# A change to a kernel

A Trainium2 kernel in Tile for eight cores. Each change is traced through the code before it is run; then its result is given, and at the end why.

## The inputs

From the reference program:

~~~python
kernel_name = 'mk_adj_resnorm_d2_adj_64_8d294f'
def setup_float32(seed: int = 0):
    np.random.seed(seed)
    _w = jnp.asarray
    def _rec_inputs():
        import jax
        import jax.numpy as jnp
        _gk = jax.random.key(0)
        x = -0.006082 + 1.001 * jax.random.normal(jax.random.fold_in(_gk, 1), (128, 128, 64), jnp.float32)
        _a = jax.random.bernoulli(jax.random.fold_in(_gk, 2), 0.03125, (128, 128, 128))
        _a = jnp.logical_or(_a, jnp.swapaxes(_a, -1, -2))
        _a = jnp.logical_or(_a, jnp.eye(128, dtype=bool))
        _af = _a.astype(jnp.float32)
        _af = _af * jax.random.uniform(jax.random.fold_in(_gk, 3), (128, 128, 128), jnp.float32, 0.05, 4.42607)
        adj = _af
        return x, adj
    x, adj = _rec_inputs()
    def _L0_gnn_setup():
        import jax, jax.numpy as jnp
        import numpy as np
        key = jax.random.key(0)
        ks = jax.random.split(key, 6)
        B, N, F, H, O = (2, 512, 64, 192, 64)
        x = jax.random.normal(ks[0], (B, N, F), dtype=jnp.float32)
        adj = jax.random.normal(ks[1], (B, N, N), dtype=jnp.float32)
        W1 = jax.random.normal(ks[2], (2 * F, H), dtype=jnp.float32) * (1.0 / np.sqrt(2 * F))
        b1 = jax.random.normal(ks[3], (H,), dtype=jnp.float32) * 0.02
        W2 = jax.random.normal(ks[4], (H, O), dtype=jnp.float32) * (1.0 / np.sqrt(H))
        b2 = jax.random.normal(ks[5], (O,), dtype=jnp.float32) * 0.02
        return {'x': x, 'adj': adj, 'W1': W1, 'b1': b1, 'W2': W2, 'b2': b2}
    _L0_gnn_all = _L0_gnn_setup()
    _L0_gnn_in = {k: v for k, v in _L0_gnn_all.items() if k in ('W1', 'b1', 'W2', 'b2', )}
    del _L0_gnn_all
    def _L1_gnn_setup():
        import jax, jax.numpy as jnp
        import numpy as np
        key = jax.random.key(0)
        ks = jax.random.split(key, 8)
        B, N, D, H, O = (4, 4096, 64, 128, 64)
        feat = jax.random.normal(ks[0], (B, N, D), dtype=jnp.float32)
        adj = jax.random.uniform(ks[1], (B, N, N), dtype=jnp.float32)
        def lin(k, fan_in, fan_out):
            k1, k2 = jax.random.split(k)
            bound = 1.0 / np.sqrt(fan_in)
            W = jax.random.uniform(k1, (fan_in, fan_out), minval=-bound, maxval=bound, dtype=jnp.float32)
            b = jax.random.uniform(k2, (fan_out,), minval=-bound, maxval=bound, dtype=jnp.float32)
            return (W, b)
        W1, b1 = lin(ks[2], D, H)
        W2, b2 = lin(ks[3], H, H)
        W3, b3 = lin(ks[4], H, O)
        return {'feat': feat, 'adj': adj, 'W1': W1, 'b1': b1, 'W2': W2, 'b2': b2, 'W3': W3, 'b3': b3}
    _L1_gnn_all = _L1_gnn_setup()
    _L1_gnn_in = {k: v for k, v in _L1_gnn_all.items() if k in ('W1', 'b1', 'W2', 'b2', 'W3', 'b3', )}
    del _L1_gnn_all
    return {
        "x": x,
        "adj": adj,
        "L0_gnn_W1": _L0_gnn_in["W1"],
        "L0_gnn_b1": _L0_gnn_in["b1"],
        "L0_gnn_W2": _L0_gnn_in["W2"],
        "L0_gnn_b2": _L0_gnn_in["b2"],
        "L1_gnn_W1": _L1_gnn_in["W1"],
        "L1_gnn_b1": _L1_gnn_in["b1"],
        "L1_gnn_W2": _L1_gnn_in["W2"],
        "L1_gnn_b2": _L1_gnn_in["b2"],
        "L1_gnn_W3": _L1_gnn_in["W3"],
        "L1_gnn_b3": _L1_gnn_in["b3"],
    }
def setup_inputs():
    return {k: jnp.asarray(v).astype(jnp.bfloat16) for k, v in setup_float32(0).items()}
~~~

## The kernel

This version passes the check below.

~~~python
import numpy as np
import ml_dtypes
from contextlib import ExitStack
from concourse import mybir
import concourse.bass as bass
from concourse.libnrt import PhysicalAddress, get_dma_mask_from_physical
from concourse.libnrt_rust import logical_to_physical_core_id
BF = mybir.dt.bfloat16
F32 = mybir.dt.float32
OP = mybir.AluOpType
ACTF = mybir.ActivationFunctionType
ENG = mybir.EngineType
NB = 16
N = 128
F = 64
H = 192
EPS = 1e-5
BIG = 8192.0
BLOCKS = [
    [(1, 128, 0, 0, 0, 0), (2, 128, 0, 0, 0, 0), (3, 128, 0, 0, 0, 0), (4, 128, 0, 0, 0, 0)],
    [(5, 128, 24, 4, 25, 2), (6, 128, 23, 4, 26, 2), (7, 126, 22, 4, 0, 0), (10, 82, 19, 6, 0, 0)],
    [(8, 114, 21, 4, 0, 0), (9, 100, 20, 6, 0, 0), (11, 64, 18, 8, 0, 0), (12, 48, 17, 10, 0, 0),
     (13, 36, 16, 14, 0, 0), (14, 26, 15, 18, 0, 0)],
]
VL = 18
VR = 2
EXT = VL + N + VR
BANKW = [sum(m + l + r for (_, m, _, l, _, r) in blk) for blk in BLOCKS]
BANKO = [0, BANKW[0], BANKW[0] + BANKW[1]]
E = sum(BANKW)
NMAX = 4
def _blocks():
    res = []
    for bi, blk in enumerate(BLOCKS):
        off = 0
        for (d, m, dl, l, dr, r) in blk:
            res.append((bi, off, d, m, dl, l, dr, r))
            off += m + l + r
    return res
ALL = _blocks()
def _cnt():
    c = np.zeros(N, np.float32)
    for (_, _, d, m, dl, l, dr, r) in ALL:
        c[:m] += 1
        c[:l] += 1
        c[:r] += 1
    return c
def input_shard_spec():
    C = ("core_a", "core_b", "hbm")
    return {"x": (C, None, None), "adj": (C, None, None)}
def kernel(tc, ins, outs):
    nc = tc.nc
    x, adj, out = ins["x"], ins["adj"], outs[0]
    V, S, PE, G = nc.vector, nc.scalar, nc.tensor, nc.gpsimd
    ii = np.arange(N)
    ident = np.eye(N)
    up = np.triu(np.ones((N, N)), 1) - BIG * np.eye(N)
    tcmp = np.where(ii[:, None] < ii[None, :], 0.5, -0.5)
    ones = np.ones((N, N))
    iext = np.concatenate([np.arange(VL)[::-1], np.arange(N), np.arange(VR)])
    iext = np.repeat(iext[None, :], N, 0)
    sel = np.zeros((N, N))
    selb = np.zeros((N, N))
    for p in range(N):
        sel[p % 64, p] = 1
        sel[64 + p % 64, p] = 1
        selb[64 + p % 64, p] = -1
    cen = np.kron(np.eye(2), np.eye(F) - np.ones((F, F)) / F)
    cb = np.concatenate([ones, -ones, tcmp, up, iext, ident, cen, sel, selb], 1).astype(ml_dtypes.bfloat16)
    NCB = cb.shape[1]
    cb_d = nc.inline_tensor(cb, name="cb")
    cf_d = nc.inline_tensor(np.stack([ii, np.full(N, BIG + 1), _cnt(), np.full(N, -0.5)], 1).astype(np.float32), name="cf")
    with ExitStack() as st:
        cp = st.enter_context(tc.sbuf_pool(name="const", bufs=1))
        big = st.enter_context(tc.sbuf_pool(name="big", bufs=1))
        wk = st.enter_context(tc.sbuf_pool(name="wk", bufs=2))
        rp = st.enter_context(tc.sbuf_pool(name="rp", bufs=6))
        zp = st.enter_context(tc.psum_pool(name="zp", bufs=5))
        pp = st.enter_context(tc.psum_pool(name="pp", bufs=2))
        yp = st.enter_context(tc.psum_pool(name="yp", bufs=1))
        adjT = big.tile([N, NB, N], BF, name="adjT")
        xz = big.tile([N, NB // 2, 2, 2, F], BF, name="xz")
        cbt = cp.tile([N, NCB], BF, name="cbt")
        cft = cp.tile([N, 4], F32, name="cft")
        w1t = cp.tile([N, H], BF, name="w1t")
        def load_adjT(g):
            nc.sync.dma_start_transpose(
                out=adjT[:, 4 * g:4 * g + 4, :].rearrange("p b j -> p (b j)"),
                in_=adj[4 * g:4 * g + 4].rearrange("b j k -> (b j) k"))
        WA = cp.tile([N, 3, N], BF, name="WA")
        WB = cp.tile([N, 2 * H + 2 * F], BF, name="WB")
        W2A = cp.tile([N, F], BF, name="W2A")
        W2B = cp.tile([N, N], BF, name="W2B")
        b1c = cp.tile([N, 2], BF, name="b1c")
        b2b = cp.tile([N, F], BF, name="b2b")
        G1z = cp.tile([N, 2, N], BF, name="G1z")
        G2 = cp.tile([N, N], BF, name="G2")
        G3 = cp.tile([N, F], BF, name="G3")
        gb = cp.tile([N, 2], BF, name="gb")
        g3b = cp.tile([N, F], BF, name="g3b")
        w2 = ins["L0_gnn_W2"]
        b1 = ins["L0_gnn_b1"]
        C0 = 4 * N + EXT
        G.memset(WA[:], 0.0)
        G.memset(WB[:], 0.0)
        G.memset(W2B[:], 0.0)
        G.memset(G1z[:], 0.0)
        V.memset(xz[:, :, 0, 1, :], 0.0)
        V.memset(xz[:, :, 1, 0, :], 0.0)
        xv = x.rearrange("(p h) j f -> h j p f", h=2)
        xtv = x.rearrange("(p h) j f -> h p j f", h=2)
        load_adjT(0)
        nc.scalar.dma_start(out=cbt[:, 0:C0], in_=cb_d[:, 0:C0])
        nc.sync.dma_start(out=w1t[:], in_=ins["L0_gnn_W1"][:, :])
        nc.scalar.dma_start(out=cbt[:, C0:], in_=cb_d[:, C0:])
        nc.scalar.dma_start(out=cft[:], in_=cf_d[:, :])
        for h in range(2):
            nc.sync.dma_start(out=xz[:, :, h, h, :], in_=xv[h])
        nc.scalar.dma_start(out=W2A[:], in_=w2[0:128, :])
        nc.scalar.dma_start(out=b1c[:, 0:1], in_=b1[0:128].rearrange("(p o) -> p o", o=1))
        load_adjT(1)
        load_adjT(2)
        load_adjT(3)
        for h in range(2):
            hs = slice(64 * h, 64 * h + 64)
            G.dma_start(out=W2B[hs, hs], in_=w2[128:192, :])
            G.dma_start(out=b1c[hs, 1:2], in_=b1[128:192].rearrange("(p o) -> p o", o=1))
        G.dma_start(out=b2b[:], in_=ins["L0_gnn_b2"].rearrange("(o f) -> o f", o=1).broadcast_to([N, F]))
        for h in range(2):
            G.dma_start(out=G1z[64 * h:64 * h + 64, h, :], in_=ins["L1_gnn_W1"][:, :])
        G.dma_start(out=G2[:], in_=ins["L1_gnn_W2"][:, :])
        G.dma_start(out=G3[:], in_=ins["L1_gnn_W3"][:, :])
        G.dma_start(out=gb[:, 0:1], in_=ins["L1_gnn_b1"].rearrange("(p o) -> p o", o=1))
        G.dma_start(out=gb[:, 1:2], in_=ins["L1_gnn_b2"].rearrange("(p o) -> p o", o=1))
        G.dma_start(out=g3b[:], in_=ins["L1_gnn_b3"].rearrange("(o f) -> o f", o=1).broadcast_to([N, F]))
        def cslice(i):
            return cbt[:, i * N:(i + 1) * N]
        ONE, NEG, TC, U_ = [cslice(i) for i in range(4)]
        IE = cbt[:, 4 * N:C0]
        I_, CEN, SEL, SELB = [cbt[:, C0 + i * N:C0 + (i + 1) * N] for i in range(4)]
        pbig = cft[:, 1:2]
        cntc = cft[:, 2:3]
        halfc = cft[:, 3:4]
        b1f = cp.tile([N, 2], F32, name="b1f")
        gbf = cp.tile([N, 2], F32, name="gbf")
        cst = cp.tile([N, 5, 6], F32, name="cst")
        cmv = cp.tile([N, 5, 2], F32, name="cmv")
        ncen = [0]
        def center(src, rows, name):
            i = ncen[0]
            ncen[0] += 1
            dst = cp.tile([N, F], BF, name=name)
            V.bn_stats(cst[rows, i, :], src)
            V.bn_aggr(cmv[rows, i, :], cst[rows, i, :])
            V.tensor_scalar(dst[rows, :], src, cmv[rows, i, 0:1], None, OP.subtract)
            return dst
        mT = big.tile([N, NB, N], BF, name="mT")
        Pm = big.tile([N, NB, EXT], BF, name="Pm")
        PmT = big.tile([N, NB, N], BF, name="PmT")
        R = big.tile([N, NB, EXT], BF, name="R")
        Sg = big.tile([N, NB, E], BF, name="Sg")
        xsT = big.tile([N, NB // 2, EXT], BF, name="xsT")
        xT = big.tile([N, NB // 2, N], BF, name="xT")
        Pk = big.tile([N, NB // 2, 2 * H + 2 * F], BF, name="Pk")
        AT = big.tile([N, NB // 2, 3, N], BF, name="AT")
        M4 = big.tile([N, NB, EXT], BF, name="M4")
        Bw = big.tile([N, NB, F], BF, name="Bw")
        x1 = big.tile([N, NB, F], BF, name="x1")
        fin = big.tile([N, 4, 256], BF, name="fin")
        def ps():
            return pp.tile([N, 512], F32, name="pst", tag="pp")
        def flat(ap):
            return ap.rearrange("p a b -> p (a b)")
        WT = cp.tile([N, 2, N], BF, name="WT")
        def weights():
            w = ps()
            PE.matmul(w[:, 0:H], lhsT=SEL, rhs=w1t[:], start=True, stop=True, skip_group_check=True)
            PE.matmul(w[:, H:2 * H], lhsT=SELB, rhs=w1t[:], start=False, stop=True, skip_group_check=True)
            wt = ps()
            PE.matmul(wt[:, 0:N], lhsT=w1t[:, 0:128], rhs=SELB, start=True, stop=True, skip_group_check=True)
            PE.matmul(wt[0:64, N:2 * N], lhsT=w1t[:, 128:192], rhs=SELB, start=False, stop=True, skip_group_check=True)
            S.copy(WT[:, 0, :], wt[:, 0:N])
            S.copy(WT[0:64, 1, :], wt[0:64, N:2 * N])
            for h in range(2):
                hs = slice(64 * h, 64 * h + 64)
                S.copy(WB[hs, h * H:h * H + H], w[hs, H:2 * H])
                V.tensor_copy(WA[hs, h, :], w[hs, 0:128])
                V.tensor_copy(WA[hs, 2, hs], w[hs, 128:192])
            yield
            v = ps()
            PE.matmul(v[:, 0:F], lhsT=WT[:, 0, :], rhs=W2A[:], start=True, stop=False, skip_group_check=True)
            PE.matmul(v[:, 0:F], lhsT=WT[0:64, 1, :], rhs=W2B[0:64, 0:64], start=False, stop=True, skip_group_check=True)
            for h in range(2):
                hs = slice(64 * h, 64 * h + 64)
                S.copy(WB[hs, 2 * H + h * F:2 * H + h * F + F], v[hs, 0:F])
            yield
        cens = {}
        def center_weights():
            V.tensor_copy(b1f[:], b1c[:])
            cens["W2A"] = center(W2A[:], slice(0, N), "W2Ac")
            cens["W2B"] = W2Bc = cp.tile([N, N], BF, name="W2Bc")
            G.memset(W2Bc[:], 0.0)
            for h in range(2):
                hs = slice(64 * h, 64 * h + 64)
                V.bn_stats(cst[hs, 4, :], W2B[hs, hs])
                V.bn_aggr(cmv[hs, 4, :], cst[hs, 4, :])
                V.tensor_scalar(W2Bc[hs, hs], W2B[hs, hs], cmv[hs, 4, 0:1], None, OP.subtract)
            cens["b2b"] = center(b2b[:], slice(0, N), "b2c")
            cens["G3"] = center(G3[:], slice(0, N), "G3c")
            cens["g3b"] = center(g3b[:], slice(0, N), "g3c")
            V.tensor_copy(gbf[:], gb[:])
        def sgen(bs, small):
            for (bi, off, d, m, dl, l, dr, r) in ALL:
                o = BANKO[bi] + off
                V.tensor_scalar(Sg[:, bs, o + l:o + l + m], R[:, bs, VL:VL + m], float(d), None, OP.is_equal)
                if l:
                    small.tensor_scalar(Sg[:, bs, o:o + l], R[:, bs, VL - l:VL], float(dl), None, OP.is_equal)
                if r:
                    small.tensor_scalar(Sg[:, bs, o + l + m:o + l + m + r], R[:, bs, VL + N:VL + N + r], float(dr), None, OP.is_equal)
        def prep(b0, nb, small):
            npair = nb // 2
            p0 = b0 // 2
            bs = slice(b0, b0 + nb)
            V.tensor_scalar(mT[:, bs, :], adjT[:, bs, :], 0.0, None, OP.is_gt)
            D = ps()
            PE.matmul(D[:, 0:nb * N], lhsT=ONE, rhs=flat(mT[:, bs, :]), start=True, stop=False)
            for b in range(nb):
                PE.matmul(D[:, b * N:(b + 1) * N], lhsT=mT[:, b0 + b, :], rhs=NEG, start=False, stop=(b == nb - 1))
            comp = wk.tile([N, 4, N], BF, name="comp")
            V.tensor_tensor(comp[:, 0:nb, :], D[:, 0:nb * N].rearrange("p (b j) -> p b j", b=nb), TC[:, None, :].broadcast_to([N, nb, N]), OP.is_lt)
            rn = ps()
            for b in range(nb):
                PE.matmul(rn[:, b * N:(b + 1) * N], lhsT=mT[:, b0 + b, :], rhs=U_, start=True, stop=True, skip_group_check=True)
            Rn = wk.tile([N, 4, N], BF, name="Rn")
            S.activation(flat(Rn[:])[:, 0:nb * N], rn[:, 0:nb * N], ACTF.Identity, bias=pbig)
            yield
            pc = ps()
            for b in range(nb):
                PE.matmul(pc[:, b:b + 1], lhsT=comp[:, b, :], rhs=ONE[:, 0:1], start=True, stop=True, skip_group_check=True)
                PE.matmul(pc[:, nb + b:nb + b + 1], lhsT=mT[:, b0 + b, :], rhs=ONE[:, 0:1], start=True, stop=True, skip_group_check=True)
            posc = wk.tile([N, 8], F32, name="posc")
            V.tensor_copy(posc[:, 0:2 * nb], pc[:, 0:2 * nb])
            degc = wk.tile([N, 4], BF, name="degc")
            for b in range(nb):
                V.tensor_scalar(Pm[:, b0 + b, :], IE, posc[:, b:b + 1], None, OP.is_equal)
            G.tensor_copy(degc[:, 0:nb], posc[:, nb:2 * nb])
            yield
            for q in range(npair):
                rk = ps()
                for b in range(2):
                    PE.matmul(rk[:, b * EXT:(b + 1) * EXT], lhsT=Rn[:, 2 * q + b, :], rhs=Pm[:, b0 + 2 * q + b, :],
                              start=True, stop=True, skip_group_check=True)
                S.copy(flat(R[:, b0 + 2 * q:b0 + 2 * q + 2, :]), rk[:, 0:2 * EXT])
                if q == 0 and npair > 1:
                    yield
            sgen(bs, small)
            V.tensor_scalar(M4[:, bs, VL:VL + N], R[:, bs, VL:VL + N], float(NMAX), None, OP.is_le)
            yield
            t1 = ps()
            for q in range(npair):
                for h in range(2):
                    PE.matmul(t1[:, q * N:(q + 1) * N], lhsT=xz[:, p0 + q, h, :, :].rearrange("p c f -> p (c f)"), rhs=I_,
                              start=(h == 0), stop=(h == 1), skip_group_check=True)
            S.copy(flat(xT[:, p0:p0 + npair, :]), t1[:, 0:npair * N])
            t2 = ps()
            for q in range(npair):
                for h in range(2):
                    PE.matmul(t2[:, q * EXT:(q + 1) * EXT], lhsT=xz[:, p0 + q, h, :, :].rearrange("p c f -> p (c f)"),
                              rhs=Pm[:, b0 + 2 * q + h, :], start=(h == 0), stop=(h == 1), skip_group_check=True)
            S.copy(flat(xsT[:, p0:p0 + npair, :]), t2[:, 0:npair * EXT])
            yield
            for q in range(npair):
                t3 = ps()
                PE.matmul(t3[:], lhsT=xT[:, p0 + q, :], rhs=WB[:], start=True, stop=True)
                S.copy(Pk[:, p0 + q, :], t3[:])
                t4 = ps()
                for u in range(3):
                    PE.matmul(t4[:, u * N:(u + 1) * N], lhsT=WA[:, u, :], rhs=xsT[:, p0 + q, VL:VL + N], start=True, stop=True, skip_group_check=True)
                S.activation(flat(AT[:, p0 + q, 0:2, :]), t4[:, 0:2 * N], ACTF.Identity, bias=b1f[:, 0:1])
                S.activation(AT[:, p0 + q, 2, :], t4[:, 2 * N:3 * N], ACTF.Identity, bias=b1f[:, 1:2])
                yield
            atr = wk.tile([N, 2, 3, N], BF, name="atr")
            V.tensor_scalar(atr[:, 0:npair].rearrange("p a b c -> p (a b c)"), AT[:, p0:p0 + npair].rearrange("p a b c -> p (a b c)"), 0.0, None, OP.max)
            pt = ps()
            for b in range(nb):
                PE.matmul(pt[:, b * N:(b + 1) * N], lhsT=Pm[:, b0 + b, VL:VL + N], rhs=I_, start=True, stop=True, skip_group_check=True)
            S.copy(flat(PmT[:, bs, :]), pt[:, 0:nb * N])
            yield
            t5 = ps()
            for b in range(nb):
                PE.matmul(t5[:, 4 * F + b:4 * F + b + 1], lhsT=Pm[:, b0 + b, VL:VL + N], rhs=degc[:, b:b + 1], start=True, stop=True, skip_group_check=True)
            for q in range(npair):
                PE.matmul(t5[:, q * N:(q + 1) * N], lhsT=atr[:, q, 2, :], rhs=cens["W2B"][:], start=True, stop=False, skip_group_check=True)
                for h in range(2):
                    PE.matmul(t5[:, q * N + h * F:q * N + h * F + F], lhsT=atr[:, q, h, :], rhs=cens["W2A"][:], start=False, stop=True, skip_group_check=True)
            ws = wk.tile([N, 4], F32, name="ws")
            V.tensor_scalar(ws[:, 0:nb], t5[:, 4 * F:4 * F + nb], cntc, 0.0, OP.subtract, OP.min)
            V.tensor_tensor(Bw[:, bs, :], t5[:, 0:nb * F].rearrange("p (b f) -> p b f", b=nb),
                            ws[:, 0:nb, None].broadcast_to([N, nb, F]), OP.mult)
            yield
        rstore = {}
        def evac(u, bi, r, z, p):
            w = BANKW[bi]
            cs = slice(BANKO[bi], BANKO[bi] + w)
            if bi == 0:
                V.scalar_tensor_tensor(r[:, cs].rearrange("p (l s) -> p l s", l=NMAX), z[:, 0:w].rearrange("p (l s) -> p l s", l=NMAX), -1.0,
                                       AT[:, p, u, None, :].broadcast_to([N, NMAX, N]), OP.mult, OP.max)
            else:
                S.activation(r[:, cs], z[:, 0:w], ACTF.Relu, bias=b1f[:, (u // 2):(u // 2) + 1])
        def aadd(z, u, bi, p):
            if bi:
                for (bb, off, d, m, dl, l, dr, rr) in ALL:
                    if bb == bi:
                        PE.matmul(z[:, off:off + l + m + rr], lhsT=WA[:, u, :], rhs=xsT[:, p, VL - l:VL + m + rr], start=False, stop=True, skip_group_check=True)
        def main_z(p):
            a = 2 * p
            rs = [rp.tile([N, E], BF, name="r") for _ in range(3)]
            rstore[p] = rs
            for u in range(2):
                for bi in range(3):
                    w = BANKW[bi]
                    z = zp.tile([N, 512], F32, name="z")
                    PE.matmul(z[:, 0:w], lhsT=Pk[:, p, u * H:u * H + 128], rhs=Sg[:, a + u, BANKO[bi]:BANKO[bi] + w], start=True, stop=False, skip_group_check=True)
                    aadd(z, u, bi, p)
                    evac(u, bi, rs[u], z, p)
                    yield
        def main_zb(p):
            a = 2 * p
            zs = []
            for bi in range(3):
                w = BANKW[bi]
                z = zp.tile([N, 512], F32, name="z")
                for h in range(2):
                    PE.matmul(z[64 * h:64 * h + 64, 0:w], lhsT=Pk[:, p, h * H + 128:h * H + H], rhs=Sg[:, a + h, BANKO[bi]:BANKO[bi] + w], start=True, stop=False, skip_group_check=True)
                zs.append(z)
            for bi in range(3):
                aadd(zs[bi], 2, bi, p)
                evac(2, bi, rstore[p][2], zs[bi], p)
        ystore = {}
        def w2a(p):
            a = 2 * p
            Y = yp.tile([N, 512], F32, name="Y")
            ystore[p] = Y
            rs = rstore[p]
            st_ = False
            for h in range(2):
                PE.matmul(Y[64 * h:64 * h + 64, 0:EXT], lhsT=Pk[:, p, 2 * H + h * F:2 * H + h * F + F], rhs=M4[:, a + h, :], start=True, stop=True, skip_group_check=True)
            for (bi, off, d, m, dl, l, dr, rr) in ALL:
                o = BANKO[bi] + off
                for h in range(2):
                    PE.matmul(Y[64 * h:64 * h + 64, VL - l:VL + m + rr], lhsT=W2A[:], rhs=rs[h][:, o:o + l + m + rr], start=st_, stop=True, skip_group_check=True)
                st_ = False
        def w2b(p):
            Y = ystore[p]
            rs = rstore[p]
            for (bi, off, d, m, dl, l, dr, rr) in ALL:
                o = BANKO[bi] + off
                PE.matmul(Y[:, VL - l:VL + m + rr], lhsT=W2B[:], rhs=rs[2][:, o:o + l + m + rr], start=False, stop=True, skip_group_check=True)
        def epi(p):
            a = 2 * p
            Y = ystore[p]
            yv = wk.tile([N, VL + VR], F32, name="yv")
            yb = wk.tile([N, N], BF, name="yb")
            S.copy(yv[:, 0:VL], Y[:, 0:VL])
            S.copy(yv[:, VL:], Y[:, VL + N:EXT])
            S.copy(yb[:, VL:], Y[:, 2 * VL:VL + N])
            V.tensor_tensor(yv[:, VL - VR:VL], yv[:, VL - VR:VL], yv[:, VL:][:, ::-1], OP.add)
            V.tensor_tensor(yb[:, 0:VL], Y[:, VL:2 * VL], yv[:, 0:VL][:, ::-1], OP.add)
            yield
            tp = ps()
            PE.matmul(tp[:, 0:N], lhsT=yb[:], rhs=CEN, start=True, stop=True)
            ysb = wk.tile([N, N], BF, name="ysb")
            V.tensor_tensor(ysb[:], tp[:, 0:N], flat(Bw[:, a:a + 2, :]), OP.add)
            yield
            l0 = ps()
            PE.matmul(l0[:, 0:N], lhsT=xT[:, p, :], rhs=CEN, start=True, stop=False, skip_group_check=True)
            for h in range(2):
                PE.matmul(l0[:, h * F:(h + 1) * F], lhsT=mT[:, a + h, :], rhs=cens["b2b"][:], start=False, stop=False, skip_group_check=True)
            for h in range(2):
                PE.matmul(l0[:, h * F:(h + 1) * F], lhsT=PmT[:, a + h, :], rhs=ysb[:, h * F:(h + 1) * F], start=False, stop=(h == 1), skip_group_check=True)
            layernorm(l0, 2, x1[:, a:a + 2, :])
            yield
        def layernorm(src, nb, dst):
            stt = wk.tile([N, nb, 6], F32, name="bnst%d" % nb)
            mv = wk.tile([N, nb, 2], F32, name="bnmv%d" % nb)
            for b in range(nb):
                V.bn_stats(stt[:, b, :], src[:, b * F:(b + 1) * F])
            for b in range(nb):
                V.bn_aggr(mv[:, b, :], stt[:, b, :])
            rs_ = wk.tile([N, nb], F32, name="rstd%d" % nb)
            V.tensor_scalar(rs_[:], mv[:, :, 1], EPS, None, OP.add)
            G.tensor_tensor(rs_[:], rs_[:], halfc.broadcast_to([N, nb]), OP.pow)
            V.tensor_tensor(dst, src[:, 0:nb * F].rearrange("p (b f) -> p b f", b=nb), rs_[:, :, None].broadcast_to([N, nb, F]), OP.mult)
        def elu(src, bias, dst):
            e = wk.tile([N, 512], BF, name="elue")
            S.activation(e[:], src[:], ACTF.Exp, bias=bias)
            V.tensor_scalar(e[:], e[:], 1.0, -1.0, OP.min, OP.add)
            V.scalar_tensor_tensor(dst, src[:], bias, e[:], OP.add, OP.max)
        def layer1(g):
            b0 = 4 * g
            ag = ps()
            for q in range(2):
                for h in range(2):
                    b = b0 + 2 * q + h
                    PE.matmul(ag[64 * h:64 * h + 64, q * N:(q + 1) * N], lhsT=x1[:, b, :], rhs=adjT[:, b, :], start=True, stop=True, skip_group_check=True)
            agb = wk.tile([N, 2 * N], BF, name="agb")
            S.copy(agb[:], ag[:, 0:2 * N])
            x1b = wk.tile([N, 4, F], BF, name="x1b")
            G.tensor_tensor(x1b[:], x1[:, b0:b0 + 4, :], cens["g3b"][:, None, :].broadcast_to([N, 4, F]), OP.add)
            yield
            h1p = ps()
            for h in range(2):
                PE.matmul(h1p[:, h * 256:(h + 1) * 256], lhsT=G1z[:, h, :], rhs=agb[:], start=True, stop=True, skip_group_check=True)
            h1 = wk.tile([N, 512], BF, name="h1")
            elu(h1p, gbf[:, 0:1], h1[:])
            yield
            h2p = ps()
            PE.matmul(h2p[:], lhsT=G2[:], rhs=h1[:], start=True, stop=True)
            h2 = wk.tile([N, 512], BF, name="h2")
            elu(h2p, gbf[:, 1:2], h2[:])
            yield
            o3 = ps()
            iv = I_.rearrange("p (j c) -> p j c", c=4)
            for c in range(4):
                for t in range(2):
                    for b in range(4):
                        q, h = b // 2, b % 2
                        oc = o3[32 * b:32 * b + 32, c * F:(c + 1) * F]
                        if t == 0:
                            PE.matmul(oc, lhsT=iv[:, :, c], rhs=x1b[:, b, :], start=(c == 0), stop=False, skip_group_check=True)
                        else:
                            hv = h2[:, h * 256 + q * N:h * 256 + q * N + N].rearrange("p (j c) -> p j c", c=4)
                            PE.matmul(oc, lhsT=hv[:, :, c], rhs=cens["G3"][:], start=False, stop=True, skip_group_check=True)
            layernorm(o3, 4, fin[:, g, :].rearrange("p (c f) -> p c f", c=4))
            yield
        class Side:
            def __init__(self):
                self.q = []
            def add(self, gen, rest):
                self.q.append([gen, rest, 0])
            def slot(self):
                for c in self.q:
                    c[2] -= 1
                for i, c in enumerate(self.q):
                    if c[2] <= 0:
                        try:
                            next(c[0])
                            c[2] = c[1]
                            self.q.append(self.q.pop(i))
                        except StopIteration:
                            self.q.pop(i)
                        return
            def finish(self, gen):
                for c in list(self.q):
                    if c[0] is gen:
                        self.q.remove(c)
                for _ in gen:
                    pass
            def drain(self):
                while self.q:
                    for c in self.q:
                        c[2] = 0
                    self.slot()
        every = big.tile([N, 8, 4, 256], BF, name="every")
        side = Side()
        G.memset(M4[:, :, 0:VL], 0.0)
        G.memset(M4[:, :, VL + N:], 0.0)
        preps = {}
        def add_prep(key, b0, nb, rest):
            preps[key] = prep(b0, nb, G)
            side.add(preps[key], rest)
        epis = {}
        def epi_layer1(p):
            yield from epis[p]
            side.finish(epis[p - 1])
            yield from layer1(p // 2)
        with tc.manual_schedule(engines={ENG.PE}):
            wg = weights()
            first = prep(0, 2, V)
            next(first)
            next(wg)
            next(first)
            center_weights()
            next(wg)
            for _ in first:
                pass
            add_prep(1, 2, 2, 1)
            for p in range(8):
                if p in preps:
                    side.finish(preps[p])
                if p == 0:
                    add_prep(2, 4, 4, 2)
                elif p in (2, 4):
                    add_prep(p + 2, 2 * p + 4, 4, 2)
                for _ in main_z(p):
                    side.slot()
                if p > 0:
                    w2a(p - 1)
                main_zb(p)
                side.slot()
                if p > 0:
                    w2b(p - 1)
                    side.slot()
                    epis[p - 1] = epi(p - 1)
                    side.add(epi_layer1(p - 1) if p % 2 == 0 else epis[p - 1], 3)
                side.slot()
            w2a(7)
            w2b(7)
            epis[7] = epi(7)
            side.add(epi_layer1(7), 0)
            side.drain()
        ov = out[:, :, :].rearrange("b j o -> (b j o)").rearrange("(r g p f) -> p (r g) f", g=4, p=N, f=256)
        nc.sync.dma_start(out=ov[:, 0:4, :], in_=fin[:])
        with tc.collective(replica_groups=[list(range(8))], shared_outs=[every[:]], sems=1) as cc:
            (recv,) = cc.sems
            for arm in tc.SwitchCoreId([ENG.Pool]):
                me = arm.logical % 8
                phys = [logical_to_physical_core_id(arm.logical - me + r, arm.node_id_4) for r in range(8)]
                dst = PhysicalAddress.from_phys(phys[0], node_id=arm.node_id_4)
                masks = [get_dma_mask_from_physical(p_, phys[0]) for p_ in phys]
                if me == 0:
                    cc.wait_entry_barrier(synchronizes=[every[:]])
                    cc.wait_inc(recv, sum(bin(m).count("1") for m in masks[1:]), acquire=[every[:]])
                    G.dma_start(out=ov[:, 4:32, :], in_=every[:, 1:8].rearrange("p r g f -> p (r g) f"))
                else:
                    cc.remote_dma(flat(every[:, me, :, :]), flat(fin[:]), remote_sem=recv,
                                  pid=dst.pnc, routing_id=dst.rid, dma_engine_mask=masks[me])
~~~

## The check

Each version is built for the chip and then run in the instruction-level simulator with its race detector on. The run must end, and the outputs must be finite and agree with the reference within bounds. A version can fail by a data race, a semaphore race, a deadlock, NaN or inf, wrong values, a read of memory that it has not written, or a refusal by the build. The simulator fills memory that was never written with NaN and refuses most reads of bytes that still belong to an earlier tile. Tile gives a tile its slot at its first write; tiles of one tag take their slots in the order in which the code first writes them, while other ready work may be reordered; a deadlock over slots is found when the kernel is built. The race detector takes semaphore waits and drains, with what follows from them, as order. Queue order serves between TensorE's matmuls and transposes, except in the row-tile case below; on another engine it does not order a compute instruction's write after an earlier compute instruction's read, whatever the distance. It also counts as data races, when nothing orders them, two engines on one PSUM bank and 32-partition quadrant, reads included; two matmuls from different row tiles of one tiling mode into one bank and quadrant; and two Pool instructions in which different Q7 cores both read or both write the same 16 partitions, the cores being counted from each operand's start partition. A wait on an engine's compute instruction covers its earlier compute instructions. Most reads of SBUF or PSUM bytes last written under another tensor's name are refused, padding included.

## Change 1, to the kernel above

~~~diff
--- before.py
+++ after.py
@@ -118,13 +118,15 @@
             nc.sync.dma_start(out=xz[:, :, h, h, :], in_=xv[h])
         nc.scalar.dma_start(out=W2A[:], in_=w2[0:128, :])
         nc.scalar.dma_start(out=b1c[:, 0:1], in_=b1[0:128].rearrange("(p o) -> p o", o=1))
+        for h in range(2):
+            hs = slice(64 * h, 64 * h + 64)
+            nc.scalar.dma_start(out=b1c[hs, 1:2], in_=b1[128:192].rearrange("(p o) -> p o", o=1))
         load_adjT(1)
         load_adjT(2)
         load_adjT(3)
         for h in range(2):
             hs = slice(64 * h, 64 * h + 64)
             G.dma_start(out=W2B[hs, hs], in_=w2[128:192, :])
-            G.dma_start(out=b1c[hs, 1:2], in_=b1[128:192].rearrange("(p o) -> p o", o=1))
         G.dma_start(out=b2b[:], in_=ins["L0_gnn_b2"].rearrange("(o f) -> o f", o=1).broadcast_to([N, F]))
         for h in range(2):
             G.dma_start(out=G1z[64 * h:64 * h + 64, h, :], in_=ins["L1_gnn_W1"][:, :])
@@ -196,7 +198,6 @@
             yield
         cens = {}
         def center_weights():
-            V.tensor_copy(b1f[:], b1c[:])
             cens["W2A"] = center(W2A[:], slice(0, N), "W2Ac")
             cens["W2B"] = W2Bc = cp.tile([N, N], BF, name="W2Bc")
             G.memset(W2Bc[:], 0.0)
@@ -205,12 +206,16 @@
                 V.bn_stats(cst[hs, 4, :], W2B[hs, hs])
                 V.bn_aggr(cmv[hs, 4, :], cst[hs, 4, :])
                 V.tensor_scalar(W2Bc[hs, hs], W2B[hs, hs], cmv[hs, 4, 0:1], None, OP.subtract)
+            yield
             cens["b2b"] = center(b2b[:], slice(0, N), "b2c")
             cens["G3"] = center(G3[:], slice(0, N), "G3c")
             cens["g3b"] = center(g3b[:], slice(0, N), "g3c")
             V.tensor_copy(gbf[:], gb[:])
-        def sgen(bs, small):
+            yield
+        def sgen(bs, small, banks):
             for (bi, off, d, m, dl, l, dr, r) in ALL:
+                if bi not in banks:
+                    continue
                 o = BANKO[bi] + off
                 V.tensor_scalar(Sg[:, bs, o + l:o + l + m], R[:, bs, VL:VL + m], float(d), None, OP.is_equal)
                 if l:
@@ -221,7 +226,6 @@
             npair = nb // 2
             p0 = b0 // 2
             bs = slice(b0, b0 + nb)
-            V.tensor_scalar(mT[:, bs, :], adjT[:, bs, :], 0.0, None, OP.is_gt)
             D = ps()
             PE.matmul(D[:, 0:nb * N], lhsT=ONE, rhs=flat(mT[:, bs, :]), start=True, stop=False)
             for b in range(nb):
@@ -251,9 +255,12 @@
                     PE.matmul(rk[:, b * EXT:(b + 1) * EXT], lhsT=Rn[:, 2 * q + b, :], rhs=Pm[:, b0 + 2 * q + b, :],
                               start=True, stop=True, skip_group_check=True)
                 S.copy(flat(R[:, b0 + 2 * q:b0 + 2 * q + 2, :]), rk[:, 0:2 * EXT])
-                if q == 0 and npair > 1:
-                    yield
-            sgen(bs, small)
+                yield
+            sgen(bs, small, (0,))
+            yield
+            sgen(bs, small, (1,))
+            yield
+            sgen(bs, small, (2,))
             V.tensor_scalar(M4[:, bs, VL:VL + N], R[:, bs, VL:VL + N], float(NMAX), None, OP.is_le)
             yield
             t1 = ps()
@@ -333,9 +340,12 @@
                 for h in range(2):
                     PE.matmul(z[64 * h:64 * h + 64, 0:w], lhsT=Pk[:, p, h * H + 128:h * H + H], rhs=Sg[:, a + h, BANKO[bi]:BANKO[bi] + w], start=True, stop=False, skip_group_check=True)
                 zs.append(z)
-            for bi in range(3):
+            evac(2, 0, rstore[p][2], zs[0], p)
+            yield
+            for bi in range(1, 3):
                 aadd(zs[bi], 2, bi, p)
                 evac(2, bi, rstore[p][2], zs[bi], p)
+                yield
         ystore = {}
         def w2a(p):
             a = 2 * p
@@ -378,8 +388,7 @@
                 PE.matmul(l0[:, h * F:(h + 1) * F], lhsT=mT[:, a + h, :], rhs=cens["b2b"][:], start=False, stop=False, skip_group_check=True)
             for h in range(2):
                 PE.matmul(l0[:, h * F:(h + 1) * F], lhsT=PmT[:, a + h, :], rhs=ysb[:, h * F:(h + 1) * F], start=False, stop=(h == 1), skip_group_check=True)
-            layernorm(l0, 2, x1[:, a:a + 2, :])
-            yield
+            yield from layernorm(l0, 2, x1[:, a:a + 2, :])
         def layernorm(src, nb, dst):
             stt = wk.tile([N, nb, 6], F32, name="bnst%d" % nb)
             mv = wk.tile([N, nb, 2], F32, name="bnmv%d" % nb)
@@ -390,7 +399,10 @@
             rs_ = wk.tile([N, nb], F32, name="rstd%d" % nb)
             V.tensor_scalar(rs_[:], mv[:, :, 1], EPS, None, OP.add)
             G.tensor_tensor(rs_[:], rs_[:], halfc.broadcast_to([N, nb]), OP.pow)
+            yield
+            yield
             V.tensor_tensor(dst, src[:, 0:nb * F].rearrange("p (b f) -> p b f", b=nb), rs_[:, :, None].broadcast_to([N, nb, F]), OP.mult)
+            yield
         def elu(src, bias, dst):
             e = wk.tile([N, 512], BF, name="elue")
             S.activation(e[:], src[:], ACTF.Exp, bias=bias)
@@ -431,8 +443,7 @@
                         else:
                             hv = h2[:, h * 256 + q * N:h * 256 + q * N + N].rearrange("p (j c) -> p j c", c=4)
                             PE.matmul(oc, lhsT=hv[:, :, c], rhs=cens["G3"][:], start=False, stop=True, skip_group_check=True)
-            layernorm(o3, 4, fin[:, g, :].rearrange("p (c f) -> p c f", c=4))
-            yield
+            yield from layernorm(o3, 4, fin[:, g, :].rearrange("p (c f) -> p c f", c=4))
         class Side:
             def __init__(self):
                 self.q = []
@@ -474,35 +485,47 @@
             yield from epis[p]
             side.finish(epis[p - 1])
             yield from layer1(p // 2)
-        with tc.manual_schedule(engines={ENG.PE}):
+        with tc.manual_schedule(engines={ENG.PE, ENG.Activation, ENG.DVE, ENG.Pool}):
+            def mask(b0, nb):
+                V.tensor_scalar(mT[:, b0:b0 + nb, :], adjT[:, b0:b0 + nb, :], 0.0, None, OP.is_gt)
             wg = weights()
+            mask(0, 2)
             first = prep(0, 2, V)
             next(first)
             next(wg)
             next(first)
-            center_weights()
+            V.tensor_copy(b1f[:], b1c[:])
+            next(first)
             next(wg)
-            for _ in first:
-                pass
+            for _ in range(5):
+                next(first)
+            mask(2, 2)
+            cw = center_weights()
+            side.add(first, 2)
             add_prep(1, 2, 2, 1)
             for p in range(8):
                 if p in preps:
                     side.finish(preps[p])
                 if p == 0:
+                    next(cw)
+                    mask(4, 4)
                     add_prep(2, 4, 4, 2)
                 elif p in (2, 4):
+                    mask(2 * p + 4, 4)
                     add_prep(p + 2, 2 * p + 4, 4, 2)
+                if p == 1:
+                    next(cw)
                 for _ in main_z(p):
                     side.slot()
                 if p > 0:
                     w2a(p - 1)
-                main_zb(p)
-                side.slot()
+                for _ in main_zb(p):
+                    side.slot()
                 if p > 0:
                     w2b(p - 1)
+                    epis[p - 1] = epi(p - 1)
+                    side.add(epi_layer1(p - 1) if p % 2 == 0 else epis[p - 1], 2)
                     side.slot()
-                    epis[p - 1] = epi(p - 1)
-                    side.add(epi_layer1(p - 1) if p % 2 == 0 else epis[p - 1], 3)
                 side.slot()
             w2a(7)
             w2b(7)
~~~

### Trace

1. The hunks in order.
 - Two `b1c[hs, 1:2]` loads move from the Pool queue to the scalar queue.
 - `center_weights` loses the `b1f` copy and becomes a generator with two yields.
 - `sgen` takes a `banks` filter.
 - `prep` loses the `mT` compare, yields after every `rk`, and yields between the three `sgen` calls.
 - `main_zb` yields three times, and its bank-0 call no longer runs `aadd`.
 - `layernorm` becomes a generator with two yields between `OP.pow` and the last multiply, and a third after it. This touches tag `pp` (PSUM, 2 slots) and the `wk` tags.
 - The driver fixes the order of PE, Activation, DVE and Pool. It adds `mask`, puts `first` into the side queue, and changes the epilogue rest from 3 to 2.

2. `b1c` and `b1f`. The loads still fill partitions 0-63 and 64-127 of column 1, and `V.tensor_copy(b1f[:], b1c[:])` follows in the code. `b1f` is first read in the t4 step of `first`, its eighth step, and the copy stands before the third. This closes.

3. `mask`. It is called as (0,2), (2,2), (4,4), then (8,4) at p=2 and (12,4) at p=4, each before that prep's first step. All 16 blocks are covered before `ONE` by `mT` reads them.

4. `aadd` with `bi` 0 does nothing because of `if bi:`, so dropping that call alters no value. The `sgen` filter over (0,), (1,), (2,) covers every entry of `ALL`, and R is written in the earlier rk steps.

5. `cens`. The first `next(cw)` comes at p=0 before any side slot and sets W2A and W2B. The t5 step of `first` runs later, in a slot. The second `next(cw)` at p=1 sets b2b, G3, g3b and `gbf`, before `epi(0)` is made. This closes.

6. Steps of the generators. `first` (one pair) has: 1 D/rn, 2 pc, 3 rk, 4-6 sgen, 7 t1/t2, 8 t3/t4, 9 atr/pt, 10 t5. Eight `next` calls stand before the loop, so AT and Pk exist for `main_z(0)`. A prep of 4 blocks has 12 steps: two rk steps (3, 4), sgen 5-7, t1/t2 8, t3 9-10, pt 11, t5 12. `epi` has e1 yv, e2 tp, e3 l0 with statistics and pow, e4 empty, e5 the multiply. `layer1` has L1 to L3, L4 (o3 with statistics), L5 empty, L6 the multiply.

7. Do three preps in flight overrun the 2 `degc` slots? At p=0 there are 10 slots. They run: first-9, P1-1, P2-1, first-10, P1-2, P2-2, first ends, P1-3, P2-3, P1-4. The third `degc` is written in slot 6, and the first `degc` was read in slot 4 by t5. This tag is safe; `comp` and `Rn` have only P1 and P2 live together.

8. What does `layernorm` now hold? `l0 = ps()` is written in e3, and its last reader is `V.tensor_tensor(dst, src[:, 0:nb * F]...` in e5. Likewise `o3` from L4 to L6. Before the change no `pp` tile outlived a yield with a reader pending. `pp` has `bufs=2`, and zp 5 + pp 2 + yp 1 already fill the eight PSUM banks that the Trainium skill's PSUM page gives.

9. Can two be held while a third is wanted? The side queue is run from p=1 (11 slots per trip: 6 + 3 + 1 + 1).
 - p=1: P2 runs 4, 5, 6, 7, 8 in slots 1, 3, 5, 7, 9; E0 runs e1 in slot 10; P2 runs 9 in slot 11.
 - p=2: P2 is finished and P4 added. Slots: e2, P4-1, e3, P4-2, e4, P4-3, e5, P4-4, E0 ends, P4-5, then e1 of epi(1), inside `epi_layer1(1)`, called EL.
 - p=3: P4-6, e2, P4-7, e3, P4-8, e4, P4-9, e5, P4-10, L1 of EL, P4-11. E2 was added before slot 10 and waits.
 
 One tile is held in these trips. With slots taken from a free list, the other slot serves each prep step, since D, rn, t1, t2, t3 and t4 are each read out before the next `ps()` write.

10. p=4. P4 is finished, P6 added. The queue with counts is E2(-2), EL(1), P6(0).
 - slot 1: E2 e1; slot 2: EL L2; slot 3: P6-1.
 - slot 4: E2 e2; slot 5: EL L3; slot 6: P6-2.
 - slot 7: E2 e3, so l0 takes one `pp` slot and keeps it.
 - slot 8: EL L4, so o3 takes the other and keeps it.
 - slot 9: P6-3, whose `rk = ps()` is first written by a matmul. No `pp` slot is free.
 - slot 10: E2 e4, empty. slot 11: EL L5, empty.

11. Does the release come without help from PE? The `rk` matmul waits for the e5 or L6 multiply on DVE. At p=5, `main_z(5)` begins before any side slot: a matmul into z, then `evac(u, 0, ...)`, a `V.scalar_tensor_tensor` reading z. In code order this DVE instruction precedes both multiplies, since E2 and EL get no slot until after it. Its matmul follows `rk` on PE. With both engines under `manual_schedule(engines={ENG.PE, ENG.Activation, ENG.DVE, ENG.Pool})`, the chain is: `rk` matmul waits for the multiply, the multiply stands behind the evac, the evac needs the z matmul, and that stands behind `rk`. This is a closed cycle.

12. Does the finding hang on how a slot is picked? Suppose the two slots alternate strictly. At p=2, l0 of E0 is written in slot 3, pc in slot 4 takes the other, and rk of P4-3 in slot 6 needs l0's. Before e5 in slot 7 stand the `main_zb(2)` matmuls and `evac(2, 0, ...)`, which is on DVE. The same cycle closes, earlier. Either rule ends alike.

13. Remaining places. Y has one slot. E0's e1 at p=1 precedes `w2a(1)` at p=2, and E2's e1 in slot 1 of p=4 precedes `w2a(3)`. The three z tiles of `main_zb` fit 5 slots, and each is evacuated within the same call sequence. The last `yield` in `layernorm` only delays `layer1`. `side.finish(epis[p - 1])` on an exhausted generator is harmless. No new operand changes engine legality: `mask` is SBUF to SBUF on DVE, and the moved loads write SBUF.

14. Weighing: values, initialisation and races close on the lines above. The hold of `l0` and `o3` across yields is certain in the fixed orders: two held `pp` tiles, then a third wanted ahead of both releases. It does not depend on timing. The forecast is a deadlock over slots of tag `pp`, found when the kernel is built.

Verdict before the run: it deadlocks (chance of passing: 5 in 100).

### Result

The version deadlocked.

~~~text
concourse.bass_interp.DeadlockException: Deadlock detected!
Tile pst_1305 (needed by I-1306, InstMatmult from kernel.py::255) is waiting for a slot of tag 'pp' of pool 'pp' (bufs=2); all of that tag's slots are held by pst_1232, pst_1252.
If the tiles on a line above must be live at the same time, raise bufs= for their tag or give some of them another tag.
Core 0, ins I-1307, InstMatmult from kernel.py::255 deadlocked waiting for instruction I-1306, InstMatmult from kernel.py::255 to start in instruction I-1307
Core 0, ins I-1308, InstTensorCopy from kernel.py::257 deadlocked waiting for instruction I-1306, InstMatmult from kernel.py::255 to complete in instruction I-1308
Core 0, ins I-1308, InstTensorCopy from kernel.py::257 deadlocked waiting for instruction I-1307, InstMatmult from kernel.py::255 to complete in instruction I-1308
Core 0, ins I-1309, InstMatmult from kernel.py::368 deadlocked waiting for instruction I-1307, InstMatmult from kernel.py::255 to start in instruction I-1309
Core 0, ins I-1310, InstMatmult from kernel.py::368 deadlocked waiting for instruction I-1309, InstMatmult from kernel.py::368 to start in instruction I-1310
Core 0, ins I-1311, InstMatmult from kernel.py::368 deadlocked waiting for instruction I-1310, InstMatmult from kernel.py::368 to start in instruction I-1311
Core 0, ins I-1314, InstMatmult from kernel.py::368 deadlocked waiting for instruction I-1312, InstMatmult from /opt
~~~

## Trying a fix

Steps 8 to 10 found it: `pst_1305` is P6-3's `rk`, and `pst_1232` and `pst_1252` are likely `l0` and `o3`, kept by `layernorm`'s new yields. The message is cut. The source can leave PSUM before the first yield; an SBUF copy does this and keeps the split.

~~~diff
--- before.py
+++ after.py
@@ -391,8 +391,10 @@
             yield from layernorm(l0, 2, x1[:, a:a + 2, :])
         def layernorm(src, nb, dst):
+            xc = wk.tile([N, nb * F], F32, name="lnx%d" % nb)
+            S.copy(xc[:], src[:, 0:nb * F])
             stt = wk.tile([N, nb, 6], F32, name="bnst%d" % nb)
             mv = wk.tile([N, nb, 2], F32, name="bnmv%d" % nb)
             for b in range(nb):
-                V.bn_stats(stt[:, b, :], src[:, b * F:(b + 1) * F])
+                V.bn_stats(stt[:, b, :], xc[:, b * F:(b + 1) * F])
             for b in range(nb):
                 V.bn_aggr(mv[:, b, :], stt[:, b, :])
@@ -402,5 +404,5 @@
             yield
             yield
-            V.tensor_tensor(dst, src[:, 0:nb * F].rearrange("p (b f) -> p b f", b=nb), rs_[:, :, None].broadcast_to([N, nb, F]), OP.mult)
+            V.tensor_tensor(dst, xc[:].rearrange("p (b f) -> p b f", b=nb), rs_[:, :, None].broadcast_to([N, nb, F]), OP.mult)
             yield
         def elu(src, bias, dst):
~~~

Every `pp` tile now has its last reader before its generator yields, so no held slot stands behind a later matmul. The two new `wk` tags cost 3 KiB per partition and hold at most two tiles each, the last epilogues included, as `rstd2` and `rstd4` do. Each `Y` is read by `epi` before the next `w2a`. Float32 copies keep the values. What remains is a fault hidden by the deadlock in the fixed orders. Chance of passing: 88 in 100.

The patched version passed the check.

The run confirms that the patch cures the fault, though the patched version was not run on a chip. The yields between `OP.pow` and the multiply all stay. It gives up reading PSUM directly: the `bn_stats` calls now wait for an `S.copy`, and two `lnx` tags take SBUF. The pass does not prove each moved hunk alone. The printed code shows no other `pp` tile kept over a yield.

## Why change 1 failed

The deciding rule is in the message: a tile waits while all slots of its tag are held. It becomes a deadlock when every release stands, in the fixed orders, behind work that needs the waiting instruction. Before the change, `layernorm` ran without a yield, so each `pp` tile was read out within its own step, and `manual_schedule` fixed PE's order alone.

On a chip. The build stops while the instructions are being ordered, so no program exists and nothing reaches a chip.

The trace in hindsight. The trace's forecast was right. Steps 9 and 10 decided it and hold: a recount of the side queue gives slots 7, 8 and 9 at p=4, and the message's `rk` matmul followed by `w2b` matmuls fits slot 9, the last before `w2b(3)`. Step 11 supplies the cycle through the `evac` of `main_z(5)`; the printed message is cut before that part. Step 12 left the slot-picking rule open; the message fits the free-slot reading of steps 9 and 10, not strict alternation at p=2.

To carry over. When a yield is put between a PSUM tile's write and its last read, and several engines' orders are fixed, count by hand how many tiles of that tag are held at each later allocation. Then check whether every release is emitted, in the fixed orders, behind work that needs the blocked instruction.
